# A change to a kernel

A Trainium2 kernel in Tile. Each change is traced through the code before it is run; then its result is given, and at the end why.

## The kernel

This version passes the check below. Lines that stand in the diff are not repeated here, as marked.

~~~python
from collections import deque
from contextlib import ExitStack
import concourse.bass as bass
import concourse.tile as tile
from concourse import mybir
# ... lines 6 to 11 stand in the diff
PSUM = bass.MemoryType.PSUM
P = 128
LN_EPS = 1e-5
EPS = 1e-6
NH = 16
# ... lines 17 to 22 stand in the diff
    ctx: ExitStack,
    tc: tile.TileContext,
    x: bass.AP,
    W_attn: bass.AP,
    b_attn: bass.AP,
    W_proj: bass.AP,
    b_proj: bass.AP,
    score_gain: bass.AP,
    gate_w: bass.AP,
    gate_b: bass.AP,
    w1: bass.AP,
    b1: bass.AP,
    w2: bass.AP,
    b2: bass.AP,
    wg: bass.AP,
    bg: bass.AP,
    w3: bass.AP,
    b3: bass.AP,
    out: bass.AP,
):
    nc = tc.nc
    B, T, C = x.shape
    E, _, F = w1.shape
    NT = B * T
    TB = T // P
    NTB = NT // P
# ... lines 49 to 59 stand in the diff
    ident = const.tile([P, P], F32, name="ident")
    make_identity(nc, ident)
    causal = const.tile([P, CH], F32, name="causal")
    nc.gpsimd.memset(causal, 1.0)
    nc.gpsimd.affine_select(
        out=causal, in_=causal, compare_op=ALU.is_ge, fill=0.0,
        base=0, pattern=[[1, CH]], channel_multiplier=-1,
    )
    hmask = const.tile([P, NH], F32, name="hmask")
    nc.gpsimd.memset(hmask, 1.0)
    for base, step in ((0, -D), (D - 1, D)):
        nc.gpsimd.affine_select(
            out=hmask, in_=hmask, compare_op=ALU.is_ge, fill=0.0,
            base=base, pattern=[[step, NH]], channel_multiplier=1 if step < 0 else -1,
        )
    rmask = const.tile([P, NR], F32, name="rmask")
    nc.vector.tensor_reduce(rmask, hmask.rearrange("p (g r) -> p r g", r=NR), AX.X, ALU.add)
    first = const.tile([P, E], F32, name="first")
    for e in range(E):
# ... lines 79 to 89 stand in the diff
    nc.scalar.dma_start(bp, b_proj.partition_broadcast(P))
    gain = const.tile([P, 1], F32, name="gain")
    nc.scalar.dma_start(gain, score_gain.partition_broadcast(P))
    gb = const.tile([P, E], F32, name="gb")
    nc.scalar.dma_start(gb, gate_b.partition_broadcast(P))
    Wp = const.tile([P, C], F32, name="Wp")
    nc.scalar.dma_start(Wp, W_proj)
    gw = const.tile([P, E], F32, name="gw")
# ... lines 98 to 142 stand in the diff
            for i in range(TB):
                nc.vector.bn_stats(st[:, i, :], xt[:, t0 + i, :])
                nc.vector.bn_aggr(mv[:, i, :], st[:, i, :])
            rstd = ln.tile([P, TB], F32, tag="rstd", name=f"rstd_{b}")
# ... lines 147 to 181 stand in the diff
            nc.vector.tensor_reduce(kmean, ksum, AX.X, ALU.add)
            nc.vector.tensor_scalar_mul(kmean, kmean, 1.0 / T)
            nc.vector.tensor_scalar(kT, kT, kmean, None, ALU.subtract)
            rotate(kR, kT)
            km[b], kmR[b] = [], []
            for to, src, tag in ((km[b], kT, "n"), (kmR[b], kR, "r")):
                for r in range(NR):
                    m = kpool.tile([P, T], F32, tag="km", name=f"km{tag}_{b}_{r}")
                    nc.scalar.activation(m, src, AF.Copy, scale=rmask[:, r : r + 1])
                    to.append(m)
            V[b] = vpool.tile([P, TB, VW], F32, tag="V", name=f"V_{b}")
            nc.gpsimd.memset(V[b], 1.0)
# ... lines 194 to 202 stand in the diff
                    nc.vector.tensor_tensor(
                        V[b][:, c * CB + i, : NH * (D + 1)].rearrange("p (h e) -> p h e", e=D + 1)[:, :, 0:D],
                        pv[:, i * P : (i + 1) * P].rearrange("p (h d) -> p h d", d=D),
                        bv.rearrange("p (h d) -> p h d", d=D),
                        ALU.add,
                    )
        chunks = [(b, c) for b in range(B) for c in range(NC)]
        def pass1():
            n_tiles = 0
            for b, c in chunks:
                a = small.tile([P, CB, NH], F32, tag="asum", name=f"asum_{b}_{c}")
                for i in range(CB):
                    q = slice((c * CB + i) * P, (c * CB + i + 1) * P)
                    for r in range(NR):
                        for g0 in range(2):
                            tiles = [pair(f"s1_{n_tiles + m}") for m in range(2)]
                            for m, g in enumerate((g0, g0 + 2)):
                                for k in range(NC):
                                    w = g if k == 0 else g ^ 1
                                    rows = slice(32 * w, 32 * w + 32)
                                    keys = km[b][r] if k == 0 else kmR[b][r]
                                    nc.tensor.matmul(
                                        tiles[m][:, k, :],
                                        (qT[b] if k == 0 else qR[b])[rows, q],
                                        keys[rows, k * CH : (k + 1) * CH],
                                        start=True, stop=True,
                                    )
                            for m, g in enumerate((g0, g0 + 2)):
                                h = g * NR + r
                                to = a[:, i, h : h + 1]
                                t = tiles[m].rearrange("p k n -> p (k n)")
                                if n_tiles % 3 == 2:
                                    nc.scalar.activation(t, t, AF.Abs, accum_out=to)
                                else:
                                    nc.vector.tensor_reduce(to, t, AX.X, ALU.add, apply_absolute_value=True)
                                n_tiles += 1
                        if (i, r) == (CB - 1, NR - 1):
                            scaled_queries(b, c, a)
                        yield
        scaled = set()
        qS = {}
        def scaled_queries(b, c, a):
            mad = small.tile([P, CB, NH], F32, tag="mad", name=f"mad_{b}_{c}")
            nc.vector.tensor_scalar(mad, a, 1.0 / T, EPS, ALU.mult, ALU.add)
            nc.vector.reciprocal(mad, mad)
            f = small.tile([P, CB, NH, D], F32, tag="f", name=f"f_{b}_{c}", bufs=1)
            nc.vector.tensor_scalar_mul(
                f.rearrange("p i h d -> p (i h) d"),
                mad.rearrange("p i h -> p (i h)").unsqueeze(2).to_broadcast([P, CB * NH, D]),
                gain,
            )
            pf = bank(f"pf_{b}_{c}")
            for i in range(CB):
                nc.tensor.transpose(
                    pf[:, i * P : (i + 1) * P], f[:, i, :, :].rearrange("p h d -> p (h d)"), ident
                )
            qS[b, c] = small.tile([P, CH], F32, tag="qS", name=f"qS_{b}_{c}")
            nc.vector.tensor_tensor(qS[b, c], pf, qT[b][:, c * CH : (c + 1) * CH], ALU.mult)
            scaled.add((b, c))
        later = deque()
        clock = [0]
        def after(steps, fn):
            later.append((clock[0] + steps, fn))
        def tick():
            clock[0] += 1
            for _ in range(len(later)):
                due, fn = later.popleft()
                if due <= clock[0]:
                    fn()
                else:
                    later.append((due, fn))
        def values(b, c, r, jg, us):
            acc = bank(f"av_{b}_{c}_{r}_{jg}")
            for dj in range(CB):
                off = dj * P if jg == c else 0
                for g in range(4):
                    h0 = (g * NR + r) * (D + 1)
                    nc.tensor.matmul(
                        acc[32 * g : 32 * g + 32, off:CH],
                        V[b][:, jg * CB + dj, h0 : h0 + 32],
                        us[dj][g // 2][:, g % 2, : CH - off],
                        start=(dj == 0), stop=(dj == CB - 1),
                    )
            if jg == 0:
                ys[b, c, r] = small.tile([P, CH], F32, tag="ys", name=f"ys_{b}_{c}_{r}")
                nc.scalar.copy(ys[b, c, r], acc)
            else:
                nc.vector.tensor_tensor(ys[b, c, r], acc, ys[b, c, r], ALU.add)
            if jg == c:
                after(1, lambda: normalize(b, c, r))
        def normalize(b, c, r):
            pt = bank(f"py_{b}_{c}_{r}").rearrange("p (i g e) -> p i g e", i=CB, g=4)
            y = ys.pop((b, c, r))
            for i in range(CB):
                nc.tensor.transpose(
                    pt[:, i, :, :].rearrange("p g e -> p (g e)"), y[:, i * P : (i + 1) * P], ident
                )
            rs = small.tile([P, CB, 4], F32, tag="rs", name=f"rs_{b}_{c}_{r}")
            nc.vector.tensor_scalar_add(rs, pt[:, :, :, D], EPS)
            nc.vector.reciprocal(rs, rs)
            if r == 0:
                yt[b, c] = small.tile([P, CB, C], F32, tag="yt", name=f"yt_{b}_{c}")
            nc.vector.tensor_tensor(
                yt[b, c].rearrange("p i (g q d) -> p i g q d", g=4, q=NR)[:, :, :, r, :],
                pt[:, :, :, 0:D],
                rs.unsqueeze(3).to_broadcast([P, CB, 4, D]),
                ALU.mult,
            )
# ... lines 311 to 328 stand in the diff
            for b, c in chunks:
                for r in range(NR):
                    for jg in range(c + 1):
                        us = []
                        for dj in range(CB):
                            j = jg * CB + dj
                            off = dj * P if jg == c else 0
                            w = CH - off
                            yield (b, c), w
                            us.append([])
                            tiles = [pair(f"s2_{n_tiles + m}") for m in range(2)]
                            for g in range(4):
                                rows = slice(32 * g, 32 * g + 32)
                                nc.tensor.matmul(
                                    tiles[g // 2][:, g % 2, off:CH],
                                    km[b][r][rows, j * P : (j + 1) * P],
                                    qS[b, c][rows, off:CH],
                                    start=True, stop=True,
                                )
                            for m in range(2):
                                t = tiles[m][:, :, off:CH]
                                u = upool.tile([P, 2, CH], F32, tag="u", name=f"u_{n_tiles}")
                                uw = u[:, :, :w]
                                if jg == c:
                                    nc.vector.scalar_tensor_tensor(
                                        uw, t, 0.0, causal[:, :w].unsqueeze(1).to_broadcast([P, 2, w]),
                                        ALU.max, ALU.mult,
                                    )
                                else:
                                    nc.scalar.activation(uw, t, AF.Relu)
                                nc.scalar.activation(uw, uw, AF.Square)
                                if not tail[0]:
                                    nc.gpsimd.tensor_tensor(uw, uw, uw, ALU.mult)
                                elif n_tiles % 4:
                                    nc.vector.tensor_tensor(uw, uw, uw, ALU.mult)
                                else:
# ... lines 365 to 383 stand in the diff
                prepare(n // PER_B + 1)
            while w is not None and done + w <= (n - LAG) / N1 * W2 and unit in scaled:
# ... lines 386 to 513 stand in the diff
    "L0_ffn_wg", "L0_ffn_bg", "L0_ffn_w3", "L0_ffn_b3",
]
_OUTS = [((4, 1024, 128), "float32")]
def kernel(**inputs):
    import numpy as _np
    import concourse.bacc as _bacc
    import concourse.tile as _tile
    from concourse import mybir as _mybir
    from concourse.bass_utils import run_bass_kernel_spmd as _run
    nc = _bacc.Bacc("TRN2", target_bir_lowering=False, num_devices=1)
    arrays, args = {}, []
    for name in _INS:
        a = _np.ascontiguousarray(inputs[name])
        arrays[f"in_{name}_dram"] = a
        args.append(nc.dram_tensor(f"in_{name}_dram", a.shape, _mybir.dt.from_np(a.dtype), kind="ExternalInput").ap())
    for i, (shape, dtype) in enumerate(_OUTS):
        dt = _mybir.dt.from_np(_np.dtype(dtype))
        args.append(nc.dram_tensor(f"out_{i}_dram", shape, dt, kind="ExternalOutput").ap())
    with _tile.TileContext(nc) as tc:
        layer_kernel(tc, *args)
    r = _run(nc, [arrays], core_ids=[0])
    got = tuple(r.results[0][f"out_{i}_dram"] for i in range(len(_OUTS)))
    return got[0]
~~~

## The check

Each version is built for the chip and then run in the instruction-level simulator with its race detector on. The run must end, and the outputs must be finite and agree with the reference within bounds. A version can fail by a data race, a semaphore race, a deadlock, NaN or inf, wrong values, a read of memory that it has not written, or a refusal by the build. The simulator fills memory that was never written with NaN and refuses most reads of bytes that still belong to an earlier tile. Tile gives a tile its slot at its first write; tiles of one tag take their slots in the order in which the code first writes them, while other ready work may be reordered; a deadlock over slots is found when the kernel is built.

## Change 1, to the kernel above

~~~diff
--- before.py
+++ after.py
@@ -6,6 +6,8 @@
 from concourse.masks import make_identity
 from concourse._compat import with_exitstack
 F32 = mybir.dt.float32
+I32 = mybir.dt.int32
+U32 = mybir.dt.uint32
 AF = mybir.ActivationFunctionType
 ALU = mybir.AluOpType
 AX = mybir.AxisListType
@@ -17,6 +19,7 @@
 D = 8
 NR = 4
 CH = 512
+TS = 256
 VW = NH * (D + 1) + 24
 @with_exitstack
 def layer_kernel(
@@ -49,11 +52,12 @@
     NC = T // CH
     CB = CH // P
     FB = F // P
+    SB = TS // P
+    N_TILES = (2 * NT + E * (TS - 1)) // TS
     xf = x.flatten_outer_dims().rearrange("(n p) c -> p n c", p=P)
     of = out.flatten_outer_dims().rearrange("(n p) c -> p n c", p=P)
     const = ctx.enter_context(tc.tile_pool(name="const", bufs=1))
     xt = const.tile([P, NTB, C], F32, name="xt")
-    xnT = const.tile([P, NT], F32, name="xnT")
     half = TB // 2
     for i in range(2):
         nc.sync.dma_start(xt[:, i * half : (i + 1) * half, :], xf[:, i * half : (i + 1) * half, :])
@@ -79,11 +83,8 @@
         nc.gpsimd.memset(first[:, e : e + 1], float(E - e))
     Wa = const.tile([P, 3 * C], F32, name="Wa")
     nc.scalar.dma_start(Wa, W_attn)
-    NB = E * FB
-    rows = const.tile([3 * NB + 3, P], F32, name="rows")
-    for i, b in enumerate((b1, b2, bg)):
-        nc.scalar.dma_start(rows[i * NB : (i + 1) * NB, :], b.rearrange("e (f p) -> (e f) p", p=P))
-    nc.scalar.dma_start(rows[3 * NB : 3 * NB + 3, :], b_attn.rearrange("(j p) -> j p", p=P))
+    rows = const.tile([3, P], F32, name="rows")
+    nc.scalar.dma_start(rows, b_attn.rearrange("(j p) -> j p", p=P))
     bv = const.tile([P, C], F32, name="bv")
     nc.scalar.dma_start(bv, b_attn[2 * C : 3 * C].partition_broadcast(P))
     bp = const.tile([P, C], F32, name="bp")
@@ -98,45 +99,50 @@
     nc.scalar.dma_start(gw, gate_w)
     b3s = const.tile([E, C], F32, name="b3s")
     nc.scalar.dma_start(b3s, b3)
+    bes = const.tile([E, 3, F], F32, name="bes")
+    for i, b in enumerate((b1, b2, bg)):
+        nc.scalar.dma_start(bes[:, i, :], b)
     for b in range(1, B):
         nc.sync.dma_start(xt[:, b * TB : (b + 1) * TB, :], xf[:, b * TB : (b + 1) * TB, :])
-    experts = {}
-    wpool = ctx.enter_context(tc.tile_pool(name="wpool", bufs=2))
-    def load_expert(e):
-        w1s = wpool.tile([P, F], F32, tag="w1", name=f"w1_{e}")
-        nc.sync.dma_start(w1s, w1[e])
-        w2s = wpool.tile([P, F], F32, tag="w2", name=f"w2_{e}")
-        nc.sync.dma_start(w2s, w2[e])
-        wgs = wpool.tile([P, FB, F], F32, tag="wg", name=f"wg_{e}")
-        nc.sync.dma_start(wgs, wg[e].rearrange("(k p) g -> p k g", p=P))
-        w3s = wpool.tile([P, FB, C], F32, tag="w3", name=f"w3_{e}")
-        nc.sync.dma_start(w3s, w3[e].rearrange("(k p) h -> p k h", p=P))
-        experts[e] = (w1s, w2s, wgs, w3s)
-    biasT = const.tile([P, 3 * NB + 3], F32, name="biasT")
+    biasT = const.tile([P, 3], F32, name="biasT")
+    ahead = const.tile([P, P], F32, name="ahead")
+    nc.gpsimd.memset(ahead, 1.0)
+    nc.gpsimd.affine_select(
+        out=ahead, in_=ahead, compare_op=ALU.is_gt, fill=0.0,
+        base=0, pattern=[[1, P]], channel_multiplier=-1,
+    )
+    ones = const.tile([P, P], F32, name="ones")
+    nc.gpsimd.memset(ones, 1.0)
+    dram = ctx.enter_context(tc.tile_pool(name="dram", bufs=1, space=bass.MemoryType.DRAM))
+    WX = C + 1
+    xs = dram.tile([N_TILES * TS, WX], F32, name="xs")
+    yd = dram.tile([N_TILES * TS, C], F32, name="yd")
+    xnd = dram.tile([B, P, T], F32, name="xnd")
     with ExitStack() as att:
         pool = lambda name, bufs, **kw: att.enter_context(tc.tile_pool(name=name, bufs=bufs, **kw))
         ln = pool("ln", 1)
         nat = pool("nat", 2)
-        kpool = pool("kpool", 14)
+        kpool = pool("kpool", 12)
         vpool = pool("vpool", 2)
-        upool = pool("upool", 12)
         small = pool("small", 2)
+        gate = pool("gate", 1)
+        wpool = pool("wpool", 2)
+        fp = pool("fp", 2)
         ps = pool("ps", 4, space=PSUM)
         def pair(name):
             return ps.tile([P, 2, CH], F32, tag="pair", name=name)
         def bank(name):
             return pair(name)[:, 0, :]
         pb = bank("pb")
-        nb = 3 * NB + 3
-        nc.tensor.transpose(pb[:, :nb], rows, ident[:nb, :nb])
-        nc.vector.tensor_copy(biasT, pb[:, :nb])
-        bq = biasT[:, 3 * NB : 3 * NB + 1]
-        bk = biasT[:, 3 * NB + 1 : 3 * NB + 2]
+        nc.tensor.transpose(pb[:, :3], rows, ident[:3, :3])
+        nc.vector.tensor_copy(biasT, pb[:, :3])
+        bq, bk = biasT[:, 0:1], biasT[:, 1:2]
         qT, qR, km, kmR, V, yt, ys = {}, {}, {}, {}, {}, {}, {}
         def rotate(dst, src):
             for g in range(4):
                 nc.sync.dma_start(dst[32 * g : 32 * g + 32, :], src[32 * (g ^ 1) : 32 * (g ^ 1) + 32, :])
-        def prepare(b):
+        xnT = {}
+        def normed(b, xn):
             t0 = b * TB
             st = ln.tile([P, TB, 6], F32, tag="st", name=f"st_{b}")
             mv = ln.tile([P, TB, 2], F32, tag="mv", name=f"mv_{b}")
@@ -147,35 +153,41 @@
             nc.vector.tensor_scalar_add(rstd, mv[:, :, 1], LN_EPS)
             nc.scalar.activation(rstd, rstd, AF.Sqrt)
             nc.vector.reciprocal(rstd, rstd)
-            xn = ln.tile([P, TB, C], F32, tag="xn", name=f"xn_{b}")
             for i in range(TB):
                 nc.vector.tensor_scalar(
-                    xn[:, i, :], xt[:, t0 + i, :], mv[:, i, 0:1], rstd[:, i : i + 1],
+                    xn[:, i, 0:C], xt[:, t0 + i, :], mv[:, i, 0:1], rstd[:, i : i + 1],
                     ALU.subtract, ALU.mult,
                 )
             nc.gpsimd.tensor_tensor(
                 xt[:, t0 : t0 + TB, :], xt[:, t0 : t0 + TB, :],
                 bp.unsqueeze(1).to_broadcast([P, TB, C]), ALU.add,
             )
+            xnT[b] = ln.tile([P, T], F32, tag="xnT", name=f"xnT_{b}", bufs=1)
+            for c in range(NC):
+                pt = bank(f"pt_{b}_{c}")
+                for i in range(CB):
+                    nc.tensor.transpose(pt[:, i * P : (i + 1) * P], xn[:, c * CB + i, 0:C], ident)
+                nc.scalar.copy(xnT[b][:, c * CH : (c + 1) * CH], pt)
+            if b:
+                nc.sync.dma_start(xnd[b], xnT[b])
+        def prepare(b):
+            if b:
+                xnT[b] = ln.tile([P, T], F32, tag="xnT", name=f"xnTb_{b}", bufs=1)
+                nc.sync.dma_start(xnT[b], xnd[b])
             qT[b] = nat.tile([P, T], F32, tag="qT", name=f"qT_{b}")
             qR[b] = nat.tile([P, T], F32, tag="qR", name=f"qR_{b}")
             kT = ln.tile([P, T], F32, tag="kT", name=f"kT_{b}")
-            kR = ln.tile([P, TB, C], F32, tag="xn", name=f"kR_{b}").rearrange("p n c -> p (n c)")
+            kR = ln.tile([P, T], F32, tag="kR", name=f"kR_{b}")
             ksum = ln.tile([P, NC], F32, tag="ksum", name=f"ksum_{b}")
             for c in range(NC):
-                pt = bank(f"pxn_{b}_{c}")
-                for i in range(CB):
-                    nc.tensor.transpose(pt[:, i * P : (i + 1) * P], xn[:, c * CB + i, :], ident)
-                at = slice(b * T + c * CH, b * T + (c + 1) * CH)
                 here = slice(c * CH, (c + 1) * CH)
-                nc.scalar.copy(xnT[:, at], pt)
                 pk = bank(f"pk_{b}_{c}")
-                nc.tensor.matmul(pk, Wa[:, C : 2 * C], xnT[:, at], start=True, stop=True)
+                nc.tensor.matmul(pk, Wa[:, C : 2 * C], xnT[b][:, here], start=True, stop=True)
                 nc.scalar.activation(
                     kT[:, here], pk, AF.Identity, bias=bk, accum_out=ksum[:, c : c + 1]
                 )
                 pq = bank(f"pq_{b}_{c}")
-                nc.tensor.matmul(pq, Wa[:, 0:C], xnT[:, at], start=True, stop=True)
+                nc.tensor.matmul(pq, Wa[:, 0:C], xnT[b][:, here], start=True, stop=True)
                 nc.scalar.activation(qT[b][:, here], pq, AF.Identity, bias=bq)
             rotate(qR[b], qT[b])
             kmean = ln.tile([P, 1], F32, tag="kmean", name=f"kmean_{b}")
@@ -194,9 +206,9 @@
             for c in range(NC):
                 pv = bank(f"pv_{b}_{c}")
                 for i in range(CB):
-                    s0 = b * T + (c * CB + i) * P
+                    s0 = (c * CB + i) * P
                     nc.tensor.matmul(
-                        pv[:, i * P : (i + 1) * P], xnT[:, s0 : s0 + P], Wa[:, 2 * C : 3 * C],
+                        pv[:, i * P : (i + 1) * P], xnT[b][:, s0 : s0 + P], Wa[:, 2 * C : 3 * C],
                         start=True, stop=True,
                     )
                 for i in range(CB):
@@ -311,18 +323,23 @@
             if r == NR - 1:
                 after(1, lambda: transpose_y(b, c))
         def transpose_y(b, c):
-            pt = bank(f"pyT_{b}_{c}")
+            pt = pair(f"pyT_{b}_{c}")
             for i in range(CB):
-                nc.tensor.transpose(pt[:, i * P : (i + 1) * P], yt[b, c][:, i, :], ident)
+                nc.tensor.transpose(pt[:, 0, i * P : (i + 1) * P], yt[b, c][:, i, :], ident)
+                nc.tensor.transpose(pt[:E, 1, i * P : (i + 1) * P], we[:, (b * NC + c) * CB + i, :], ident)
             yT = small.tile([P, CH], F32, tag="yT", name=f"yT_{b}_{c}")
-            nc.scalar.copy(yT, pt)
-            after(1, lambda: project(b, c, yT))
-        def project(b, c, yT):
+            nc.scalar.copy(yT, pt[:, 0, :])
+            wT = small.tile([E, CH], F32, tag="wT", name=f"wT_{b}_{c}")
+            nc.vector.tensor_copy(wT, pt[:E, 1, :])
+            after(1, lambda: project(b, c, yT, wT))
+        def project(b, c, yT, wT):
             pp = bank(f"pp_{b}_{c}").rearrange("p (i k) -> p i k", i=CB)
             for i in range(CB):
-                nc.tensor.matmul(pp[:, i, :], yT[:, i * P : (i + 1) * P], Wp, start=True, stop=True)
+                nc.tensor.matmul(pp[:, i, :], yT[:, i * P : (i + 1) * P], Wp, start=True, stop=False)
+                nc.tensor.matmul(pp[:, i, :], wT[:, i * P : (i + 1) * P], b3s, start=False, stop=True)
             t0 = b * TB + c * CB
             nc.vector.tensor_tensor(xt[:, t0 : t0 + CB, :], pp, xt[:, t0 : t0 + CB, :], ALU.add)
+            added(b * NC + c)
         tail = [False]
         def pass2():
             n_tiles = 0
@@ -365,19 +382,238 @@
                                     nc.scalar.activation(uw, uw, AF.Square)
                                 us[-1].append(u)
                                 n_tiles += 1
-                        after(2, lambda b=b, c=c, r=r, jg=jg, us=us: values(b, c, r, jg, us))
+                        after(1, lambda b=b, c=c, r=r, jg=jg, us=us: values(b, c, r, jg, us))
+        grid = [P, NTB, E]
+        over = lambda t: t.unsqueeze(2).to_broadcast(grid)
+        flat = lambda t: t.rearrange("p n e -> p (n e)")
+        we = gate.tile(grid, F32, name="we")
+        slot = [gate.tile([P, NTB], U32, name=f"slot_{k}") for k in range(2)]
+        owner = gate.tile([P, N_TILES], I32, name="owner")
+        biases = gate.tile([P, 3, FB, N_TILES], F32, name="biases")
+        def route(gp, xn):
+            plg = bank("plg")[:, : NTB * E].rearrange("p (n e) -> p n e", e=E)
+            for b in range(B):
+                for i in range(TB):
+                    nc.tensor.matmul(
+                        plg[:, b * TB + i, :], xnT[b][:, i * P : (i + 1) * P], gw, start=True, stop=True
+                    )
+                if b + 1 < B:
+                    normed(b + 1, xn[:, (b + 1) * TB : (b + 2) * TB, :])
+            lg = gp.tile(grid, F32, name="lg")
+            nc.vector.tensor_tensor(lg, plg, gb.unsqueeze(1).to_broadcast(grid), ALU.add)
+            top, hot = [], []
+            for k in range(2):
+                v = gp.tile([P, NTB], F32, name=f"v_{k}")
+                nc.vector.tensor_reduce(v, lg, AX.X, ALU.max)
+                o = gp.tile(grid, F32, name=f"hot_{k}")
+                nc.vector.tensor_tensor(o, lg, over(v), ALU.is_equal)
+                nc.vector.tensor_tensor(o, o, first.unsqueeze(1).to_broadcast(grid), ALU.mult)
+                m = gp.tile([P, NTB], F32, name=f"m_{k}")
+                nc.vector.tensor_reduce(m, o, AX.X, ALU.max)
+                nc.vector.tensor_tensor(o, o, over(m), ALU.is_equal)
+                if k == 0:
+                    nc.vector.scalar_tensor_tensor(flat(lg), flat(o), -3.0e38, flat(lg), ALU.mult, ALU.add)
+                top.append(v)
+                hot.append(o)
+            both = gp.tile(grid, F32, name="both")
+            nc.vector.tensor_tensor(both, hot[0], hot[1], ALU.add)
+            pn = pair("pn")
+            nc.tensor.matmul(pn[:, 0, : NTB * E], ahead, flat(both), start=True, stop=True)
+            nc.tensor.matmul(pn[:, 1, : NTB * E], ones, flat(both), start=True, stop=True)
+            ex = gp.tile([P, NTB], F32, name="ex")
+            nc.vector.tensor_tensor(ex, top[1], top[0], ALU.subtract)
+            nc.scalar.activation(ex, ex, AF.Exp)
+            pr = [gp.tile([P, NTB], F32, name=f"pr_{k}") for k in range(2)]
+            nc.vector.tensor_scalar_add(pr[0], ex, 1.0)
+            nc.vector.reciprocal(pr[0], pr[0])
+            nc.vector.tensor_tensor(pr[1], ex, pr[0], ALU.mult)
+            sums = [gp.tile([P, NTB + 1, E], F32, name=f"sums_{k}") for k in range(2)]
+            nc.vector.memset(sums[0][:, 0:1, :], 0.0)
+            nc.vector.tensor_copy(flat(sums[0][:, 1:, :]), pn[:, 1, : NTB * E])
+            step = 1
+            while step <= NTB:
+                a, o = sums
+                nc.vector.tensor_copy(o[:, :step, :], a[:, :step, :])
+                nc.vector.tensor_tensor(o[:, step:, :], a[:, step:, :], a[:, : NTB + 1 - step, :], ALU.add)
+                sums.reverse()
+                step *= 2
+            before = sums[0]
+            full = NT // TS
+            over_k = gp.tile([P, E, full], F32, name="over_k")
+            nc.vector.tensor_tensor(
+                over_k, before[:, NTB, :].unsqueeze(2).to_broadcast([P, E, full]),
+                steps[:, :full].unsqueeze(1).to_broadcast([P, E, full]), ALU.is_gt,
+            )
+            ends = [gp.tile([P, E], F32, name=f"ends_{k}") for k in range(2)]
+            own = gp.tile([P, E], F32, name="own")
+            nc.vector.tensor_reduce(own, over_k, AX.X, ALU.add)
+            nc.vector.tensor_copy(ends[0], own)
+            step = 1
+            while step < E:
+                a, o = ends
+                nc.vector.tensor_copy(o[:, :step], a[:, :step])
+                nc.vector.tensor_tensor(o[:, step:], a[:, step:], a[:, : E - step], ALU.add)
+                ends.reverse()
+                step *= 2
+            end = ends[0]
+            start = ends[1]
+            nc.vector.tensor_tensor(start, end, own, ALU.subtract)
+            nc.vector.tensor_scalar_mul(start, start, float(TS))
+            at = gp.tile(grid, F32, name="at")
+            nc.vector.tensor_tensor(flat(at), pn[:, 0, : NTB * E], flat(before[:, :NTB, :]), ALU.add)
+            nc.vector.tensor_tensor(at, at, start.unsqueeze(1).to_broadcast(grid), ALU.add)
+            for k in range(2):
+                o = gp.tile(grid, F32, name=f"at_{k}")
+                nc.vector.tensor_tensor(o, at, hot[k], ALU.mult)
+                f = gp.tile([P, NTB], F32, name=f"slotf_{k}")
+                nc.vector.tensor_reduce(f, o, AX.X, ALU.add)
+                nc.vector.tensor_copy(slot[k], f)
+            past = gp.tile([P, N_TILES, E], F32, name="past")
+            nc.vector.tensor_tensor(
+                past, tiles_f.unsqueeze(2).to_broadcast([P, N_TILES, E]),
+                end.unsqueeze(1).to_broadcast([P, N_TILES, E]), ALU.is_ge,
+            )
+            of_tile = gp.tile([P, N_TILES], F32, name="of_tile")
+            nc.vector.tensor_reduce(of_tile, past, AX.X, ALU.add)
+            nc.vector.tensor_scalar_min(of_tile, of_tile, float(E - 1))
+            nc.vector.tensor_copy(owner, of_tile)
+            one = gp.tile([E, N_TILES], F32, name="one")
+            nc.vector.tensor_scalar(one, of_tile[:E, :], expert_f[:E, :], None, ALU.is_equal)
+            pbs = bank("pbs")[:, : 3 * FB * N_TILES].rearrange("p (i f n) -> p i f n", i=3, f=FB)
+            for i in range(3):
+                for f in range(FB):
+                    nc.tensor.matmul(pbs[:, i, f, :], bes[:, i, f * P : (f + 1) * P], one, start=True, stop=True)
+            nc.vector.tensor_copy(
+                biases.rearrange("p i f n -> p (i f n)"), pbs.rearrange("p i f n -> p (i f n)")
+            )
+            for k in range(2):
+                nc.vector.tensor_copy(xn[:, :, C], pr[k])
+                for n in range(NTB):
+                    nc.gpsimd.indirect_dma_start(
+                        out=xs, out_offset=bass.IndirectOffsetOnAxis(ap=slot[k][:, n : n + 1], axis=0),
+                        in_=xn[:, n, :], in_offset=None,
+                    )
+            nc.vector.tensor_tensor(hot[0], hot[0], over(pr[0]), ALU.mult)
+            nc.vector.tensor_tensor(hot[1], hot[1], over(pr[1]), ALU.mult)
+            nc.vector.tensor_tensor(we, hot[0], hot[1], ALU.add)
+        loaded, zs, ss = {}, {}, {}
+        def load(i):
+            e = nc.sync.value_load(owner[0:1, i : i + 1], min_val=0, max_val=E - 1)
+            this = bass.DynSlice(e, 1)
+            xg = fp.tile([P, SB, WX], F32, tag="xg", name=f"xg_{i}")
+            nc.sync.dma_start(xg, xs[i * TS : (i + 1) * TS, :].rearrange("(n p) c -> p n c", p=P))
+            w1s = wpool.tile([P, F], F32, tag="w1", name=f"w1_{i}")
+            nc.sync.dma_start(w1s, w1[this, :, :].rearrange("e p f -> p (e f)"))
+            w2s = wpool.tile([P, F], F32, tag="w2", name=f"w2_{i}")
+            nc.sync.dma_start(w2s, w2[this, :, :].rearrange("e p f -> p (e f)"))
+            wgs = wpool.tile([P, FB, F], F32, tag="wg", name=f"wg_{i}")
+            nc.sync.dma_start(wgs, wg[this, :, :].rearrange("e (k p) g -> p (e k) g", p=P))
+            w3s = wpool.tile([P, FB, C], F32, tag="w3", name=f"w3_{i}")
+            nc.sync.dma_start(w3s, w3[this, :, :].rearrange("e (k p) h -> p (e k) h", p=P))
+            loaded[i] = (xg, w1s, w2s, wgs, w3s)
+        def up(i):
+            xg, w1s, w2s, _, _ = loaded[i]
+            pt = bank(f"px_{i}")
+            for n in range(SB):
+                nc.tensor.transpose(pt[:, n * P : (n + 1) * P], xg[:, n, 0:C], ident)
+            xT = fp.tile([P, TS], F32, tag="xT", name=f"xT_{i}")
+            nc.scalar.copy(xT, pt[:, :TS])
+            hs = pair(f"h_{i}").rearrange("p k (f n) -> p k f n", f=FB)
+            for f in range(FB):
+                for k, w in enumerate((w1s, w2s)):
+                    nc.tensor.matmul(hs[:, k, f, :], w[:, f * P : (f + 1) * P], xT, start=True, stop=True)
+            z = fp.tile([P, FB, TS], F32, tag="z", name=f"z_{i}")
+            for f in range(FB):
+                nc.scalar.activation(z[:, f, :], hs[:, 0, f, :], AF.Identity, bias=biases[:, 0, f, i : i + 1])
+                nc.vector.scalar_tensor_tensor(
+                    z[:, f, :], hs[:, 1, f, :], biases[:, 1, f, i : i + 1], z[:, f, :], ALU.add, ALU.mult
+                )
+            zs[i] = z
+        def mix(i):
+            wgs = loaded[i][3]
+            z = zs.pop(i)
+            s = fp.tile([P, FB, TS], F32, tag="s", name=f"s_{i}")
+            pg = bank(f"g_{i}").rearrange("p (g n) -> p g n", g=FB)
+            for g in range(FB):
+                for f in range(FB):
+                    nc.tensor.matmul(
+                        pg[:, g, :], wgs[:, f, g * P : (g + 1) * P], z[:, f, :],
+                        start=(f == 0), stop=(f == FB - 1),
+                    )
+                nc.scalar.activation(s[:, g, :], pg[:, g, :], AF.Silu, bias=biases[:, 2, g, i : i + 1])
+            ss[i] = s
+        def down(i):
+            xg, _, _, _, w3s = loaded.pop(i)
+            s = ss.pop(i)
+            py = bank(f"y_{i}").rearrange("p (n c) -> p n c", c=C)[:, :SB, :]
+            for n in range(SB):
+                for g in range(FB):
+                    nc.tensor.matmul(
+                        py[:, n, :], s[:, g, n * P : (n + 1) * P], w3s[:, g, :],
+                        start=(g == 0), stop=(g == FB - 1),
+                    )
+            y = fp.tile([P, SB, C], F32, tag="y", name=f"ye_{i}")
+            nc.vector.tensor_tensor(y, py, xg[:, :, C:WX].to_broadcast([P, SB, C]), ALU.mult)
+            nc.sync.dma_start(yd[i * TS : (i + 1) * TS, :].rearrange("(n p) c -> p n c", p=P), y)
+        def expert_steps():
+            for i in range(N_TILES + 1):
+                if i < N_TILES:
+                    load(i)
+                if i:
+                    mix(i - 1)
+                    down(i - 1)
+                if i < N_TILES:
+                    up(i)
+                yield
+        times = {}
+        def added(t):
+            times[t] = times.get(t, 0) + 1
+            if times[t] == 2:
+                nc.sync.dma_start(of[:, t * CB : (t + 1) * CB, :], xt[:, t * CB : (t + 1) * CB, :])
+        def collect(t):
+            for k in range(2):
+                got = fp.tile([P, CB, C], F32, tag="got", name=f"got_{t}_{k}")
+                for i in range(CB):
+                    n = t * CB + i
+                    nc.gpsimd.indirect_dma_start(
+                        out=got[:, i, :], out_offset=None, in_=yd,
+                        in_offset=bass.IndirectOffsetOnAxis(ap=slot[k][:, n : n + 1], axis=0),
+                    )
+                nc.vector.tensor_tensor(xt[:, t * CB : (t + 1) * CB, :], got, xt[:, t * CB : (t + 1) * CB, :], ALU.add)
+            added(t)
         N1 = len(chunks) * CB * NR
         PER_B = N1 // B
         W2 = B * NR * sum(
             CH - (dj * P if jg == c else 0) for c in range(NC) for jg in range(c + 1) for dj in range(CB)
         )
         LAG = PER_B * 5 // 8
-        prepare(0)
-        for e in range(2):
-            load_expert(e)
-        one, two = pass1(), pass2()
+        FIRST, LAST = PER_B // 4, N1 - PER_B * 3 // 8
+        with ExitStack() as routing:
+            gp = routing.enter_context(tc.tile_pool(name="route", bufs=1, side="right"))
+            xn = gp.tile([P, NTB, WX], F32, name="xn")
+            zero = gp.tile([P, N_TILES * TS * WX // P // 6], F32, name="zero")
+            nc.gpsimd.memset(zero, 0.0)
+            zn = N_TILES * TS * WX // P // 6
+            for i in range(6):
+                nc.sync.dma_start(
+                    xs.rearrange("(p n) c -> p (n c)", p=P)[:, i * zn : (i + 1) * zn], zero
+                )
+            steps = gp.tile([P, NT // TS], F32, name="steps")
+            tiles_f = gp.tile([P, N_TILES], F32, name="tiles_f")
+            expert_f = gp.tile([P, 1], F32, name="expert_f")
+            for t, pattern, cm in (
+                (steps, [[TS, NT // TS]], 0), (tiles_f, [[1, N_TILES]], 0), (expert_f, [[0, 1]], 1)
+            ):
+                nc.gpsimd.iota(
+                    t, pattern=pattern, base=0, channel_multiplier=cm, allow_small_or_imprecise_dtypes=True
+                )
+            normed(0, xn[:, :TB, :])
+            prepare(0)
+            route(gp, xn)
+        upool = att.enter_context(tc.tile_pool(name="upool", bufs=10, side="right"))
+        one, two, three = pass1(), pass2(), expert_steps()
         unit, w = next(two)
-        done = 0
+        done = tiles_done = chunks_done = 0
         for n in range(N1):
             next(one)
             if n % PER_B == LAG + 4 and n // PER_B + 1 < B:
@@ -386,128 +622,21 @@
                 done += w
                 unit, w = next(two, (None, None))
                 tick()
+            while tiles_done < N_TILES + 1 and tiles_done <= (n - FIRST) / (LAST - FIRST) * (N_TILES + 1):
+                next(three)
+                tiles_done += 1
+            if tiles_done == N_TILES + 1 and chunks_done < NT // CH and n % 4 == 3:
+                collect(chunks_done)
+                chunks_done += 1
         tail[0] = True
         while w is not None:
             unit, w = next(two, (None, None))
             tick()
+            if chunks_done < NT // CH:
+                collect(chunks_done)
+                chunks_done += 1
         while later:
             tick()
-    with ExitStack() as ffn:
-        pool = lambda name, bufs, **kw: ffn.enter_context(tc.tile_pool(name=name, bufs=bufs, **kw))
-        gp = pool("gp", 1)
-        hp = pool("hp", 3)
-        ps_h = pool("ps_h", 6, space=PSUM)
-        ps_y = pool("ps_y", 2, space=PSUM)
-        plg = ps_y.tile([P, CB, P], F32, tag="y", name="plg")
-        plg = plg.rearrange("p i k -> p (i k)")[:, : NTB * E].rearrange("p (n e) -> p n e", e=E)
-        for n in range(NTB):
-            nc.tensor.matmul(plg[:, n, :], xnT[:, n * P : (n + 1) * P], gw, start=True, stop=True)
-        grid = [P, NTB, E]
-        over = lambda t: t.unsqueeze(2).to_broadcast(grid)
-        flat = lambda t: t.rearrange("p n e -> p (n e)")
-        lg = gp.tile(grid, F32, name="lg")
-        nc.vector.tensor_tensor(lg, plg, gb.unsqueeze(1).to_broadcast(grid), ALU.add)
-        top, hot = [], []
-        for r in range(2):
-            v = gp.tile([P, NTB], F32, name=f"v_{r}")
-            nc.vector.tensor_reduce(v, lg, AX.X, ALU.max)
-            o = gp.tile(grid, F32, name=f"hot_{r}")
-            nc.vector.tensor_tensor(o, lg, over(v), ALU.is_equal)
-            nc.vector.tensor_tensor(o, o, first.unsqueeze(1).to_broadcast(grid), ALU.mult)
-            m = gp.tile([P, NTB], F32, name=f"m_{r}")
-            nc.vector.tensor_reduce(m, o, AX.X, ALU.max)
-            nc.vector.tensor_tensor(o, o, over(m), ALU.is_equal)
-            if r == 0:
-                nc.vector.scalar_tensor_tensor(flat(lg), flat(o), -3.0e38, flat(lg), ALU.mult, ALU.add)
-            top.append(v)
-            hot.append(o)
-        ex = gp.tile([P, NTB], F32, name="ex")
-        nc.vector.tensor_tensor(ex, top[1], top[0], ALU.subtract)
-        nc.scalar.activation(ex, ex, AF.Exp)
-        p1 = gp.tile([P, NTB], F32, name="p1")
-        nc.vector.tensor_scalar_add(p1, ex, 1.0)
-        nc.vector.reciprocal(p1, p1)
-        nc.vector.tensor_tensor(ex, ex, p1, ALU.mult)
-        we = gp.tile(grid, F32, name="we")
-        nc.vector.tensor_tensor(hot[0], hot[0], over(p1), ALU.mult)
-        nc.vector.tensor_tensor(hot[1], hot[1], over(ex), ALU.mult)
-        nc.vector.tensor_tensor(we, hot[0], hot[1], ALU.add)
-        zs, ss, accs = {}, {}, {}
-        def bank(name):
-            return ps_h.tile([P, CH], F32, tag="h", name=name)
-        def begin(t):
-            pw = bank(f"pw_{t}")
-            for i in range(CB):
-                nc.tensor.transpose(pw[:E, i * P : (i + 1) * P], we[:, t * CB + i, :], ident)
-            wT = hp.tile([E, CH], F32, tag="wT", name=f"wT_{t}")
-            nc.vector.tensor_copy(wT, pw[:E, :])
-            pb3 = ps_y.tile([P, CB, C], F32, tag="y", name=f"pb3_{t}")
-            for i in range(CB):
-                nc.tensor.matmul(pb3[:, i, :], wT[:, i * P : (i + 1) * P], b3s, start=True, stop=True)
-            accs[t] = xt[:, t * CB : (t + 1) * CB, :]
-            nc.vector.tensor_tensor(accs[t], pb3, accs[t], ALU.add)
-        def up(t, e):
-            w1s, w2s, _, _ = experts[e]
-            rhs = xnT[:, t * CH : (t + 1) * CH]
-            z = hp.tile([P, FB, CH], F32, tag="z", name=f"z_{t}_{e}")
-            for f in range(FB):
-                p1 = bank(f"h1_{t}_{e}_{f}")
-                nc.tensor.matmul(p1, w1s[:, f * P : (f + 1) * P], rhs, start=True, stop=True)
-                p2 = bank(f"h2_{t}_{e}_{f}")
-                nc.tensor.matmul(p2, w2s[:, f * P : (f + 1) * P], rhs, start=True, stop=True)
-                at = e * FB + f
-                nc.scalar.activation(z[:, f, :], p1, AF.Identity, bias=biasT[:, at : at + 1])
-                nc.vector.scalar_tensor_tensor(
-                    z[:, f, :], p2, biasT[:, NB + at : NB + at + 1], z[:, f, :], ALU.add, ALU.mult
-                )
-            zs[t, e] = z
-        def mix(t, e):
-            _, _, wgs, _ = experts[e]
-            z = zs.pop((t, e))
-            s = hp.tile([P, FB, CH], F32, tag="s", name=f"s_{t}_{e}")
-            for g in range(FB):
-                pg = bank(f"g_{t}_{e}_{g}")
-                for f in range(FB):
-                    nc.tensor.matmul(
-                        pg, wgs[:, f, g * P : (g + 1) * P], z[:, f, :], start=(f == 0), stop=(f == FB - 1)
-                    )
-                at = 2 * NB + e * FB + g
-                nc.scalar.activation(s[:, g, :], pg, AF.Silu, bias=biasT[:, at : at + 1])
-            ss[t, e] = s
-        def down(t, e):
-            _, _, _, w3s = experts[e]
-            s = ss.pop((t, e))
-            py = ps_y.tile([P, CB, C], F32, tag="y", name=f"y_{t}_{e}")
-            for i in range(CB):
-                for g in range(FB):
-                    nc.tensor.matmul(
-                        py[:, i, :], s[:, g, i * P : (i + 1) * P], w3s[:, g, :],
-                        start=(g == 0), stop=(g == FB - 1),
-                    )
-            acc = accs[t]
-            for i in range(CB):
-                nc.vector.scalar_tensor_tensor(
-                    acc[:, i, :], py[:, i, :], we[:, t * CB + i, e : e + 1], acc[:, i, :], ALU.mult, ALU.add
-                )
-            if e == E - 1:
-                nc.sync.dma_start(of[:, t * CB : (t + 1) * CB, :], acc)
-        items = [(t, e) for e in range(E) for t in range(NT // CH)]
-        for n in range(len(items) + 2):
-            if n < len(items):
-                up(*items[n])
-            if 1 <= n <= len(items):
-                mix(*items[n - 1])
-            if n >= 2:
-                t, e = items[n - 2]
-                if t == NT // CH - 1 and e + 2 < E:
-                    load_next = e + 2
-                else:
-                    load_next = None
-                if e == 0:
-                    begin(t)
-                down(t, e)
-                if load_next is not None:
-                    load_expert(load_next)
 _INS = [
     "L0_attn_x", "L0_attn_W_attn", "L0_attn_b_attn", "L0_attn_W_proj", "L0_attn_b_proj", "L0_attn_score_gain",
     "L0_ffn_gate_w", "L0_ffn_gate_b", "L0_ffn_w1", "L0_ffn_b1", "L0_ffn_w2", "L0_ffn_b2",
~~~

### Trace

1. Hunks in order.
 - Dtypes I32 and U32, and `TS = 256`.
 - `SB` and `N_TILES`; const `xnT` goes.
 - `rows` shrinks to [3,P]; new `bes`, `ahead`, `ones`; DRAM tiles `xs`, `yd`, `xnd`; `load_expert` goes.
 - kpool 14 to 12; new `gate` and `fp`, and `wpool` moved in beside them; upool 12 to 10, moved to the right side.
 - `prepare` splits into `normed` and `prepare`; tag `xnT` has one buffer; `kR` gets its own tag.
 - `transpose_y`/`project` add a `wT` term; `values` is delayed by 1, not 2.
 - Added: `route`, `load`/`up`/`mix`/`down`, `collect`, `added`.
 - The driver interleaves three generators; the old FFN goes.

2. Shapes. `out` is (4,1024,128): NT=4096, NTB=32, TB=8, NC=2, CB=4. `hs` splits 512 columns as `(f n)` with n=256, so FB=2 and F=256. E is not printed; 8 is assumed. N_TILES = (8192+8*255)//256 = 39, the largest possible sum of per-expert ceilings. `full`=16 covers an expert taking all 4096 tokens. `zero`: 39*2*129 = 10062 = 6*1677, so six fills cover `xs` exactly.

3. Does SBUF fit? Bytes per partition, padded to 32.
 - const: 16384 xt, 3072 bes, 2048 causal, 1536 Wa, eight 512s, 256 small = 27392.
 - ln: 192+64+32+3*4096+64 = 12640. nat 16384. kpool 49152. vpool 10752.
 - small: 512+512+2048+4096+4096+128+4096+4096+4096 = 23680.
 - gate 2400. wpool 10240. fp 2*(1056+1024+2048+2048+1024+2048) = 18496.
 - Left: 171136. upool 40960. Sum 212096.

 The Trainium skill's SBUF page gives about 208 KiB usable, so only about 700 bytes remain. The earlier code by the same count: const 39872, wpool 10240, ln 8544, nat 16384, kpool 57344, vpool 10752, upool 49152, small 19584 = 211872. Growth is 224 bytes. The `route` pool on the right is near 36100, below upool's 40960, and it closes before upool opens. It fits, narrowly.

4. Do list-built tiles share one slot in a one-buffer pool (`slot`, `pr`, `hot`)? The removed FFN kept `hot_0` and `hot_1` live together in `gp` with bufs=1 and a name only, so distinct names give distinct slots.

5. Can `plg` deadlock? It holds one of four pair slots while `normed(1..3)` allocate six banks. A strict ring would hand `pt_2_1` the slot of `plg`, but slots come from a free pool, and three others circulate. `xnT` with one buffer: `xnT_1` waits for readers of `xnT_0`, namely `prepare(0)` and the b=0 logits, all coded earlier. Later `prepare(1)` reloads from `xnd[1]`, stored by `nc.sync.dma_start(xnd[b], xnT[b])`. No wait points backwards.

6. kpool 12. `prepare(1)` runs at n=24 while pass1 of b=0 lasts to n=31. km[0] and kmR[0] hold 8, km[1] takes 4, and kmR[1] needs the four kmR[0] slots, freed by pass1 steps coded later. Do those steps need kmR[1]? No; they read only km[0], kmR[0], qT[0] and qR[0], and may be reordered ahead. `prepare(2)` at n=56 needs km[0], last read by pass2 of b=0: the bound (n-20)/128 reaches 1/4 at n=52. Then 4+4+4 again. With 14 slots two copies already waited in this way. V_2 needs V_0: the last `values` of b=0 now runs in that same tick. The single `kR` and `kT` are last read by earlier copies.

7. upool 10 with `after(1)`. The generator calls `after` inside `next(two)`, and `tick()` follows at once, so `values` is coded before the next group's tiles. Eight u tiles are live, and ten suffice.

8. Prefix arithmetic. `ahead[p,j]` is 1 where j-p>0; as stationary operand it counts earlier partitions. `ones` gives column totals. The scan over 33 rows uses steps 1 to 32, so `before[n]` excludes column n. `ends` scans with steps 1,2,4; `start = end - own`, times 256. `slot = at*hot` summed over E is below 9984 and exact in fp32. The k=0 and k=1 slots never coincide, since `at` counts `both`.

9. Tile owner: `past` counts experts whose `end` ≤ tile index, clipped to E-1. `one` is [8,39] and `pbs` uses 234 columns of one bank. `bes` is [E,3,F], contraction over E. Legal, and written before read.

10. Could padding rows give NaN? Zero fills precede the scatters and include the weight column. A padding row yields a finite value times 0. `xn[:, :, C]` is written before each scatter set; its rewrite for k=1 waits on the 32 scatters, a dependency Tile tracks. Each scatter depends on the previous one through `xs`, a tile.

11. Expert pipeline. load(i), mix(i-1), down(i-1), up(i). Two slots of xg and weights: load(i) needs tile i-2 released, whose readers `down(i-2)` and `mix(i-2)` are coded in the previous step. Banks: `hs[:, k, f, :]` are complete single matmuls. `pg[:, g, :]` finishes g=0 before g=1 starts, so the bit clearing that the skill's PSUM page describes breaks no open group. `py` is the same. `y` multiplies one PSUM input by an SBUF broadcast.

12. `value_load` and the weight DMAs are all on sync, so the register is on the issuing engine. Merging `(e f)` with e of size 1 is a plain view; the builder's code for it is not printed.

13. `project`: `yT*Wp` with start=True, then `wT*b3s` with start=False for the same i before the next i clears bits. The K=8 operand starts at partition 0, inside the rows of the K=128 one. `we[:, (b*NC+c)*CB+i]` equals b*TB+c*CB+i.

14. Driver. FIRST=8, LAST=116; `three` yields 40 times, and the last comes at n=114. Collects run at n=115, 119, 123, 127; about 30 tail steps take the other four. All `yd` stores precede the gathers. Each chunk's `added` reaches 2 once from `project` and once from `collect`, so every output chunk is stored. The residual and `bp` are added in `normed`, before either.

15. Weighing. No fault is found. The riskiest new access is the gather of `yd` by computed slots, closed by `tiles_done == N_TILES + 1` before any `collect`. The remaining doubt is the margin of about 700 bytes and builder acceptance of the dynamic slices. The forecast is a pass.

Verdict before the run: it passes the check (chance of passing: 78 in 100).

### Result

The version passed the check. It also gave the right result on a Trainium2 chip.

## Why change 1 passed

A near version deadlocked:

~~~text
DeadlockException: Deadlock detected!
Tile V_2_3776 (needed by I-3777, InstMemset from kernel.py::205) is waiting for a slot of tag 'V' of pool 'vpool' (bufs=2); all of that tag's slots are held by V_0_262, V_1_1505.
Tile xnTb_3_5950 (needed by I-5951, InstDMACopy from kernel.py::176) is waiting for a slot of tag 'xnT' of pool 'ln' (bufs=2); all of that tag's slots are held by xnTb_1_1458, xnTb_2_3729.
Tile xg_2_1046 (needed by I-1047, InstDMACopy from kernel.py::504) is waiting for a slot of tag 'xg' of pool 'fp' (bufs=2); all of that tag's slots are held by xg_0_897, xg_1_964.
[cut]
~~~

From that version to this one (the hunks that bear on the fault; 5 others are left out):

~~~diff
--- before.py
+++ after.py
@@ -557,13 +557,12 @@
             nc.sync.dma_start(yd[i * TS : (i + 1) * TS, :].rearrange("(n p) c -> p n c", p=P), y)
         def expert_steps():
-            for i in range(N_TILES + 3):
+            for i in range(N_TILES + 1):
                 if i < N_TILES:
                     load(i)
-                if 1 <= i <= N_TILES:
-                    up(i - 1)
-                if 2 <= i <= N_TILES + 1:
-                    mix(i - 2)
-                if i >= 3:
-                    down(i - 3)
+                if i:
+                    mix(i - 1)
+                    down(i - 1)
+                if i < N_TILES:
+                    up(i)
                 yield
         times = {}
~~~

The likeliest place to break was the two-slot tag `xg` (`fp = pool("fp", 2)`). `load(i)` needs the slot of tile i-2, whose last reader is `down(i-2)`. In `expert_steps`, step i-1 runs `mix(i - 1)` and `down(i - 1)` on tile i-2, before step i calls `load(i)`, so the slot wait never points forward.

The near version ran `load(i)`, `up(i - 1)`, `mix(i - 2)`, `down(i - 3)`. There `down(0)` stands in step 3, after `load(2)` and after `up(2)`. `px_2` transposes `xg_2`, and the bank `y_0` follows `px_2` in tag `pair`. Tiles of one tag are first written in code order, so `xg_2` waits for `down(0)`, `down(0)` for its bank behind `px_2`, and `px_2` for `xg_2`.

The message names the slot end: `xg_2_1046` waits while `xg_0_897` and `xg_1_964` hold both slots. The bank half is likely; no printed line names it. The waits of `V_2_3776` and `xnTb_3_5950` are likely consequences of the blocked bank order. The deciding rule is Tile's slot order, tied to the code by the message. The near version gave no program for a chip.

The trace in hindsight. Step 11 decided it: "`down(i-2)` and `mix(i-2)` are coded in the previous step" is exactly what the near version lacked. It did not follow the `pair` order that turns a late `down` into a cycle. 

Recounted and right: 39 tiles, 212096 bytes with about 700 left, 224 bytes of growth, about 36100 for `route` (36096), 40 expert steps ending at n=114, and collects at n=115, 119, 123 and 127.

The result settles the margin of about 700 bytes and the builder's acceptance of the dynamic slices and the `(e f)` views. Step 2 assumed E=8, which is not printed; step 12 rested on builder code not printed.

To carry over. When a software pipeline is interleaved by hand over tags with two slots, check that the last reader of tile i-2 is coded before the first write of tile i. Where it is not, check whether that reader's PSUM bank queues, in its own tag, behind a tile that needs tile i.
